# A change to a kernel

A Trainium2 kernel in raw Bass. Each change is traced through the code before it is run; then its result is given, and at the end why.

## The inputs

From the reference program:

~~~python
kernel_name = 'mk_conv_preact_d2_conv_nhwc1024_r4_ba72b6'
~~~

The reference program's inputs, by name, type and shape:

~~~text
x: float32 [8, 16, 16, 256]
L0_conv_w_qkv0: float32 [256, 768]
L0_conv_w_out0: float32 [256, 256]
L0_conv_w_qkv1: float32 [256, 768]
L0_conv_w_out1: float32 [256, 256]
L1_conv_Wq: float32 [256, 256]
L1_conv_bq: float32 [256]
L1_conv_Wk: float32 [256, 256]
L1_conv_bk: float32 [256]
L1_conv_Wv: float32 [256, 256]
L1_conv_bv: float32 [256]
L1_conv_Wo: float32 [256, 256]
L1_conv_bo: float32 [256]
L1_conv_sigma: float32 [1]
~~~

## The kernel

This version passes the check below. Parts that the changes do not touch are left out, as marked.

~~~python
import concourse.bass as bass
from concourse import mybir
from contextlib import ExitStack
FP32 = mybir.dt.float32
FP32R = mybir.dt.float32r
INT32 = mybir.dt.int32
ALU = mybir.AluOpType
ACT = mybir.ActivationFunctionType
AX = mybir.AxisListType
BATCHES, SIDE, DIM = 8, 16, 256
TOKENS = SIDE * SIDE
P = 128
TT = TOKENS // P
CC = DIM // P
# ... lines 15 to 35 left out
def build(nc, x, w_qkv0, w_out0, w_qkv1, w_out1, wq, bq, wk, bk, wv, bv, wo, bo, sigma, out):
    with ExitStack() as ctx:
        def sb(name, shape, dt=FP32):
            return ctx.enter_context(nc.sbuf_tensor(name, shape, dt))
        def sem(name):
            return ctx.enter_context(nc.semaphore(name))
# ... lines 42 to 92 left out
        rstd, nbias = [t[:, 0, :] for t in coef], [t[:, 1, :] for t in coef]
        xn = [sb(f"xn{k}", [P, CC, TOKENS]) for k in range(2)]
# ... lines 95 to 128 left out
        bank = [ctx.enter_context(nc.psum_tensor(f"bank{i}", [P, 512], FP32)) for i in range(8)]
# ... lines 130 to 134 left out
        late_s_bank, late_at_bank, late_pv_bank = [bank[0], bank[2]], bank[0], bank[5]
        last_s_bank, last_at_bank, last_pv_bank = [bank[3], bank[4]], [bank[2], bank[6]], [bank[7], bank[3]]
        o_last = o_even[:, :, :, :].rearrange("p h m a -> p (h m a)").rearrange("p (c n) -> p c n", c=CC)
        t_last, vp_last, at_last, y_last, x1b_last = x_in, x_res, q[:, 0, :, :], q[:, 1, :, :], k_v[:, 0, 0, :, :]
        attn_last, exp_col_last, log_col_last = wl1[:, 0, :, :], wl1[:, 1, :, :], wl1[:, 2, :, :]
        exp_row_last, log_row_last = wl1[:, 3, :, 0:P], wl1[:, 3, :, P:2 * P]
        t_late, vp_late, at_late = [wqkv_in[:, i // CC, i % CC, 0:2 * DIM].rearrange("p (c n) -> p c n", c=CC) for i in range(3)]
        proj_bank, q_bank = [bank[0], bank[2], bank[4], bank[5]], [bank[7], bank[0]]
        norm_bank = [bank[1], bank[6]]
        first_bank = [bank[0], bank[3]]
        fold_bank, values_fold_bank, first_q_bank = bank[7], bank[1], bank[7]
        xt_first = attn
        vp_banks, at_bank, pv_bank = [bank[6], bank[7]], bank[7], bank[1]
        x_loaded, x_half_loaded, stored = sem("x_loaded"), sem("x_half_loaded"), sem("stored")
        w_loaded = [sem(f"w_loaded{i}") for i in range(2)]
        qk_loaded, first_half_ready = sem("qk_loaded"), sem("first_half_ready")
        wout_loaded, l1_loaded, bias_loaded = sem("wout_loaded"), sem("l1_loaded"), sem("bias_loaded")
        iota_done, const_step, consts_ready = sem("iota_done"), sem("const_step"), sem("consts_ready")
        blank_ready = sem("blank_ready")
        head_ready = sem("head_ready")
        w_hi_done, w_split = sem("w_hi_done"), sem("w_split")
        fold_ready, fold_hi_done, fold_split = sem("fold_ready"), sem("fold_hi_done"), sem("fold_split")
        wot_ready, wot_done, bias_step = sem("wot_ready"), sem("wot_done"), sem("bias_step")
        r_split = sem("r_split")
        xt_ready = [sem(f"xt_ready{k}") for k in range(2)]
        norm_step = [sem(f"norm_step{k}") for k in range(2)]
        mv_cleared = sem("mv_cleared")
        var_ready = [sem(f"var_ready{k}") for k in range(2)]
        rstd_ready = [sem(f"rstd_ready{k}") for k in range(2)]
        coef_ready = [sem(f"coef_ready{k}") for k in range(2)]
        xn_ready = [sem(f"xn_ready{k}") for k in range(2)]
        xn_hi_done = [sem(f"xn_hi_done{k}") for k in range(2)]
        xn_split = [sem(f"xn_split{k}") for k in range(2)]
        res_loaded, turned = sem("res_loaded"), sem("turned")
        kv_proj, kv_taken = sem("kv_proj"), sem("kv_taken")
        v_cleared, v_placed = sem("v_cleared"), [sem(f"v_placed{axis}") for axis in range(2)]
        q_proj, q_taken = sem("q_proj"), sem("q_taken")
        pe_waited = sem("pe_waited")
        kv_ready, o_ready = sem("kv_ready"), sem("o_ready")
        kv_masked, kv_masked_act = sem("kv_masked"), sem("kv_masked_act")
        o_even_done, o_done, ot_ready = sem("o_even_done"), sem("o_done"), sem("ot_ready")
        o_hi_done, o_lo_done = sem("o_hi_done"), sem("o_lo_done")
        y_ready, x1_ready, x1b_ready = sem("y_ready"), sem("x1_ready"), sem("x1b_ready")
        t_ready, t_hi_done, t_lo_done = sem("t_ready"), sem("t_hi_done"), sem("t_lo_done")
        row_done = sem("row_done")
        vp_ready, vp_hi_done, vp_lo_done = sem("vp_ready"), sem("vp_hi_done"), sem("vp_lo_done")
        s_ready, logits_done, max_ready = sem("s_ready"), sem("logits_done"), sem("max_ready")
        exp_done, sums_inverted = sem("exp_done"), sem("sums_inverted")
        soft_step, attn_ready = sem("soft_step"), sem("attn_ready")
        at_ready, at_hi_done, at_lo_done = sem("at_ready"), sem("at_hi_done"), sem("at_lo_done")
        pv_ready, out_ready = sem("pv_ready"), sem("out_ready")
        last_o_taken = sem("last_o_taken")
        late_t_taken, late_v_taken, late_at_taken = sem("late_t_taken"), sem("late_v_taken"), sem("late_at_taken")
        late_max, late_exp, late_inverse, half_stored = sem("late_max"), sem("late_exp"), sem("late_inverse"), sem("half_stored")
        x1_half, last_norm, last_hi, last_split = sem("x1_half"), sem("last_norm"), sem("last_hi"), sem("last_split")
        last_t_ready, last_t_taken, last_v_taken = sem("last_t_ready"), sem("last_t_taken"), sem("last_v_taken")
        last_logits, last_max, last_exp, last_inverse = sem("last_logits"), sem("last_max"), sem("last_exp"), sem("last_inverse")
        last_scaled, last_weights_ready = sem("last_scaled"), sem("last_weights_ready")
        last_at_ready, last_at_taken, last_pv_ready, last_y_ready = (sem("last_at_ready"), sem("last_at_taken"),
                                                                     sem("last_pv_ready"), sem("last_y_ready"))
        x_dram = x.rearrange("b h w d -> b (h w) d")
        out_dram = out.rearrange("b h w d -> b (h w) d")
# ... lines 197 to 257 left out
        def _(pool):
# ... lines 259 to 261 left out
            def turn(b):
# ... lines 263 to 265 left out
                for c in range(CC):
                    pool.tensor_tensor(xt_lo[:, c, :].rearrange("p (w h) -> p w h", w=SIDE), by_axis(xn[0][:, c, :], 0),
# ... lines 268 to 285 left out
            def add_bias(b):
                pool.wait_ge(x1_ready, b + 1)
                pool.wait_ge(out_ready, b)
                for t in range(TT):
                    last = pool.tensor_tensor(x1b[:, t, :], x1[:, t, :], bias_out[:, :], ALU.add)
# ... lines 291 to 299 left out
            def weights(b):
                pool.wait_ge(sums_inverted, b + 1)
                pool.tensor_tensor(attn[:, :, :], exp_col[:, :, :], inv_sum[:, 1, :].unsqueeze(2).broadcast_to([P, TT, TOKENS]), ALU.mult)
                pool.tensor_tensor(row_weights[:, :, :], exp_row[:, :, :], inv_sum[:, 0, :].unsqueeze(2).broadcast_to([P, TT, P]),
                                   ALU.mult).then_inc(soft_step, 1)
                pool.wait_ge(soft_step, b + 1)
                for t in range(TT):
                    own = attn[:, t, t * P:(t + 1) * P]
                    last = pool.tensor_tensor(own, row_weights[:, t, :], own, ALU.add)
# ... lines 309 to 315 left out
            add_bias(0)
            with pool.Fori(1, LAST - 1) as b:
                batch(b, True)
            batch(LAST - 1, False)
            pool.wait_ge(x1_ready, BATCHES)
            for t in range(TT):
                last = pool.tensor_tensor(x1b_last[:, t, :], x1[:, t, :], bias_out[:, :], ALU.add)
            last.then_inc(x1b_ready, 1)
            inverse_root(1, LAST)
            for t in range(TT):
                pool.wait_ge(late_inverse, t + 1)
                pool.tensor_tensor(attn[:, t, :], exp_col[:, t, :], inv_sum[:, 1, t:t + 1].broadcast_to([P, TOKENS]), ALU.mult)
                pool.tensor_tensor(row_weights[:, t, :], exp_row[:, t, :], inv_sum[:, 0, t:t + 1].broadcast_to([P, P]), ALU.mult
                                   ).then_inc(soft_step, 1)
                pool.wait_ge(soft_step, LAST + t)
                own = attn[:, t, t * P:(t + 1) * P]
                last = pool.tensor_tensor(own, row_weights[:, t, :], own, ALU.add)
            last.then_inc(attn_ready, 1)
        @block.scalar
        def _(act):
            act.dma_start(x_in[:, 1, :], x_dram[0, P:TOKENS, :]).then_inc(x_half_loaded, 16)
            act.dma_start(wl1[:, 1, :, :], wk.rearrange("(c p) n -> p c n", p=P)).then_inc(qk_loaded, 16)
            for axis, w in ((1, w_qkv1), (0, w_qkv0)):
                act.dma_start(wqkv_in[:, axis, 1, :], w[P:DIM, :]).then_inc(w_loaded[axis], 16)
            act.dma_start(wl1[:, 2, :, :], wv.rearrange("(c p) n -> p c n", p=P)).then_inc(l1_loaded, 16)
            act.dma_start(wout_in[:, 1, :, :], w_out1.rearrange("(c p) n -> p c n", p=P)).then_inc(wout_loaded, 16)
            def normalise(k, b):
                act.wait_ge(coef_ready[k], b + 1)
                act.wait_ge(xn_split[k], b - 1 if k == 0 else b)
                if k == 0:
                    act.wait_ge(turned, b)
                for c in range(CC):
                    last = act.activation(xn[k][:, c, :], norm_bank[k][:, c * TOKENS:(c + 1) * TOKENS], ACT.Identity,
                                          bias=nbias[k][:, c:c + 1], scale=rstd[k][:, c:c + 1])
                last.then_inc(xn_ready[k], 1)
            def take_kv(b, i):
                axis, t = tile_of(i)
                src = proj_bank[i]
                act.wait_ge(kv_proj, TILES * b + i + 1)
                act.activation(k_v[:, axis, t, :, :].rearrange("p i d -> p (i d)"), src[:, :], ACT.Copy).then_inc(kv_taken, 1)
            def place_rest(b):
                act.wait_ge(kv_taken, TILES * (b + 1))
                for s in range(BY_SYNC, SEQS):
                    tokens = slice(s * SIDE, (s + 1) * SIDE)
                    act.dma_start(v_wide[tokens, 0, :, s % NEAR, :], k_v[tokens, 0, :, 1, :]).then_inc(v_placed[0], 16)
            def take_q(b, i, scale=1.0, bank=None):
                act.wait_ge(q_proj, 2 * b + i + 1)
                act.activation(q[:, 1 - i, :, :].rearrange("p c n -> p (c n)"), (bank or q_bank[i])[:, :], ACT.Copy, scale=scale).then_inc(q_taken, 1)
            def mask_kv(b, axis):
                act.wait_ge(kv_ready, 2 * b + 2 - axis)
                for head in range(FOUR // HEAD):
                    own = slice(head % 2 * HEAD, (head % 2 + 1) * HEAD)
                    last = act.activation(kv[axis][:, 1, :, :, :, head // 2, own].rearrange("p t c s e -> p (t c s) e"),
                                          kv_bank[1][:, :].rearrange("p (a e) -> p a e", e=PAIR)[:, :, own], ACT.Copy,
                                          scale=head_scale[:, head:head + 1])
                last.then_inc(kv_masked_act, 1)
            def take_even(b, axis):
                act.wait_ge(o_ready, 2 * b + 2 - axis)
                for r in range(HALVES):
                    src = qkv_bank[r][:, :].rearrange("p (m s a) -> p m s a", m=TT * CC, s=2)
                    act.activation(o_even[:, r, :, :], src[:, :, 0, :], ACT.Copy, scale=parity[:, 0:1]).then_inc(o_even_done, 1)
            def split_o(b, axis, banks=ot_bank):
                act.wait_ge(ot_ready, 2 * b + 2 - axis)
                for c in range(CC):
                    last = act.activation(by_axis(o_hi[:, axis, c, :], axis),
                                          banks[1 - axis][:, c * TOKENS:(c + 1) * TOKENS].rearrange("p (s i) -> p s i", s=SIDE), ACT.Copy)
                last.then_inc(o_hi_done, 1)
# ... lines 383 to 391 left out
            def high_t(b):
                act.wait_ge(t_ready, b + 1)
                for c in range(CC):
                    last = act.activation(t_hi[:, c, :], t_bank[:, c * TOKENS:(c + 1) * TOKENS], ACT.Identity, bias=c1[:, c:c + 1])
                last.then_inc(t_hi_done, 1)
            def high_values(b, t):
                act.wait_ge(vp_ready, TT * b + t + 1)
                act.activation(vp_hi[:, t, :], vp_banks[t][:, 0:DIM], ACT.Copy).then_inc(vp_hi_done, 1)
            def attention(b):
                take_even(b, 1)
                high_t(b - 1)
                high_values(b - 1, 0)
                mask_kv(b, 0)
                high_values(b - 1, 1)
                take_even(b, 0)
                split_o(b, 1)
                take_kv(b + 1, 0)
                take_kv(b + 1, 1)
                split_o(b, 0)
                exponentials(b - 1, 0)
                exponentials(b - 1, 1)
                take_q(b + 1, 0)
            def project(b, far):
                if far:
                    normalise(0, b + 2)
                take_kv(b + 1, 2)
                take_kv(b + 1, 3)
                split_attn(b - 1)
# ... lines 420 to 426 stand in the diff
                act.activation(wqkv_hi[:, axis, :, 0:DIM], wqkv_in[:, axis, :, 0:DIM], ACT.Copy, scale=DIM ** -0.5)
            def high_kv(axis):
                act.activation(wqkv_hi[:, axis, :, DIM:3 * DIM], wqkv_in[:, axis, :, DIM:3 * DIM], ACT.Copy).then_inc(w_hi_done, 1)
            act.wait_ge(const_step, 1)
            act.activation(head_f[:, :], head_i[:, :], ACT.Copy).then_inc(head_ready, 1)
            def normalise_first():
                act.wait_ge(coef_ready[0], 1)
                act.activation(xn[0][:, 0, :], first_bank[0][:, 0:TOKENS], ACT.Identity,
                               bias=nbias[0][:, 0:1], scale=rstd[0][:, 0:1]).then_inc(xn_ready[0], 1)
            def place_first():
                act.wait_ge(v_cleared, 2)
                act.wait_ge(kv_taken, TT)
                for s in range(NEAR):
                    tokens = slice(s * SIDE, (s + 1) * SIDE)
                    act.dma_start(v_wide[tokens, 1, :, s % NEAR, :], k_v[tokens, 1, :, 1, :]).then_inc(v_placed[1], 16)
            def high_out():
                act.wait_ge(wout_loaded, 32)
                act.activation(wout_hi[:, :, :, :].rearrange("p a c n -> p (a c n)"),
                               wout_in[:, :, :, :].rearrange("p a c n -> p (a c n)"), ACT.Copy).then_inc(w_hi_done, 1)
            def high_fold(dst, step, src=y_bank):
                act.wait_ge(fold_ready, step)
                act.activation(dst[:, :, 0:DIM], src[:, :].rearrange("p (c n) -> p c n", c=CC), ACT.Copy).then_inc(fold_hi_done, 1)
            normalise_first()
            high_q(1)
            high_kv(1)
            high_q(0)
            high_kv(0)
            take_kv(0, 0)
            take_kv(0, 1)
            high_fold(g_hi, 1)
            place_first()
            take_kv(0, 2)
            take_kv(0, 3)
            act.wait_ge(kv_taken, TILES)
            for s in range(SEQS - FEW, SEQS):
                tokens = slice(s * SIDE, (s + 1) * SIDE)
                act.dma_start(v_wide[tokens, 0, :, s % NEAR, :], k_v[tokens, 0, :, 1, :]).then_inc(v_placed[0], 16)
            act.wait_ge(consts_ready, 2)
            take_q(0, 0, DIM ** -0.5, first_q_bank)
            mask_kv(0, 1)
            take_q(0, 1, DIM ** -0.5, first_q_bank)
            high_out()
            take_even(0, 1)
            mask_kv(0, 0)
            normalise(0, 1)
            take_even(0, 0)
            split_o(0, 1)
            take_kv(1, 0)
            take_q(1, 0)
            take_kv(1, 1)
            split_o(0, 0)
            take_kv(1, 2)
            normalise(0, 2)
            take_kv(1, 3)
# ... lines 481 to 487 stand in the diff
            attention(LAST - 1)
            project(LAST - 1, False)
            take_even(LAST, 1)
            mask_kv(LAST, 0)
            split_o(LAST, 1, [bank[0], None])
            act.wait_ge(t_ready, LAST)
            for c in range(CC):
                last = act.activation(t_late[:, c, :], t_bank[:, c * TOKENS:(c + 1) * TOKENS], ACT.Identity, bias=c1[:, c:c + 1])
            last.then_inc(late_t_taken, 1)
            take_even(LAST, 0)
            act.wait_ge(ot_ready, 2 * BATCHES)
            act.activation(by_axis(o_last[:, 0, :], 0), bank[3][:, 0:TOKENS].rearrange("p (s i) -> p s i", s=SIDE), ACT.Copy
                           ).then_inc(last_o_taken, 1)
            for t in range(TT):
                act.wait_ge(vp_ready, TT * (LAST - 1) + t + 1)
                act.activation(vp_late[:, t, :], vp_banks[t][:, 0:DIM], ACT.Copy).then_inc(late_v_taken, 1)
            act.wait_ge(coef_ready[1], BATCHES)
            act.wait_ge(s_ready, TT * LAST)
            act.activation(xn[1][:, 0, :], last_x_bank[0][:, 0:TOKENS], ACT.Identity, bias=nbias[1][:, 0:1], scale=rstd[1][:, 0:1]
                           ).then_inc(last_norm, 1)
            act.wait_ge(last_norm, 1)
            act.activation(xn_hi[1][:, 0, :], xn[1][:, 0, :], ACT.Copy).then_inc(last_hi, 1)
            def late_exponentials(t):
                act.wait_ge(late_max, t + 1)
                act.activation(exp_row[:, t, :], log_row[:, t, :], ACT.Exp, bias=neg_max[:, 0, t:t + 1], accum_out=exp_sum[:, 0, t:t + 1])
                act.activation(exp_col[:, t, :], log_col[:, t, :], ACT.Exp, bias=neg_max[:, 1, t:t + 1], accum_out=exp_sum[:, 1, t:t + 1]
                               ).then_inc(late_exp, 1)
            def take_last_values(t):
# ... lines 516 to 540 left out
        def _(dve):
# ... lines 542 to 560 left out
            def statistics(k, b, banks=None):
                banks = banks or [norm_bank[k]] * CC
                dve.wait_ge(xt_ready[k], b + 1)
                for c in range(CC):
                    last = dve.bn_stats(moments[k][:, c, :], banks[c][:, c * TOKENS:(c + 1) * TOKENS])
                last.then_inc(norm_step[k], 1)
                dve.wait_ge(norm_step[k], STEPS * b + 1)
                dve.memset(gate[:, :], 0.0)
                for c in range(CC):
                    last = dve.bn_aggr(mv[k][:, :, c], moments[k][:, c, :])
                last.then_inc(norm_step[k], 1)
            def group_variance(k, b):
                dve.wait_ge(norm_step[k], STEPS * b + 2)
                dve.transpose(turned_mv[k][:, 0:2, :], mv[k][:, :, :]).then_inc(norm_step[k], 1)
                dve.wait_ge(norm_step[k], STEPS * b + 3)
                dve.tensor_reduce(group_sum[k][:, :], turned_mv[k][:, 0, :].rearrange("p (g i) -> p g i", g=GROUPS), AX.X, ALU.add
                                  ).then_inc(norm_step[k], 1)
                dve.wait_ge(norm_step[k], STEPS * b + 4)
                dve.scalar_tensor_tensor(off_mean[k][:, :].rearrange("p (g i) -> p g i", g=GROUPS),
                                         group_sum[k][:, :].unsqueeze(2).broadcast_to([P, GROUPS, GROUP]), 1.0 / GROUP,
                                         turned_mv[k][:, 0, :].rearrange("p (g i) -> p g i", g=GROUPS), ALU.mult, ALU.subtract
                                         ).then_inc(norm_step[k], 1)
                dve.wait_ge(norm_step[k], STEPS * b + 5)
                dve.tensor_tensor(turned_mv[k][:, 2, :], off_mean[k][:, :], off_mean[k][:, :], ALU.mult).then_inc(norm_step[k], 1)
                dve.wait_ge(norm_step[k], STEPS * b + 6)
                dve.tensor_reduce(square_sum[k][:, :], turned_mv[k][:, 1:3, :].rearrange("p s (g i) -> p g s i", g=GROUPS), AX.XY, ALU.add
                                  ).then_inc(norm_step[k], 1)
                dve.wait_ge(norm_step[k], STEPS * b + 7)
                dve.tensor_scalar(var_eps[k][:, :], square_sum[k][:, :], 1.0 / GROUP, EPS, ALU.mult, ALU.add).then_inc(var_ready[k], 1)
            def coefficients(k, b):
                dve.wait_ge(rstd_ready[k], b + 1)
                dve.scalar_tensor_tensor(rstd_nbias[k][:, 1, :], group_sum[k][:, :], -1.0 / GROUP, rstd_nbias[k][:, 0, :], ALU.mult, ALU.mult
                                         ).then_inc(norm_step[k], 1)
# ... lines 594 to 599 stand in the diff
                dve.wait_ge(xn_hi_done[k], b if k == 0 else b + 1)
                dve.tensor_tensor(xn_lo[k][:, :, :], xn[k][:, :, :], xn_hi[k][:, :, :].bitcast(FP32), ALU.subtract).then_inc(xn_split[k], 1)
            def mask_kv(b, axis):
                dve.wait_ge(kv_ready, 2 * b + 2 - axis)
                for pair in range(2):
                    last = dve.tensor_tensor(kv[axis][:, 0, :, :, :, pair, :].rearrange("p t c s e -> p (t c s) e"),
                                             kv_bank[0][:, :].rearrange("p (a e) -> p a e", e=PAIR),
                                             block_mask[:, pair * PAIR:(pair + 1) * PAIR].unsqueeze(1).broadcast_to([P, TT * CC * NEAR, PAIR]),
                                             ALU.mult)
                last.then_inc(kv_masked, 1)
            def take_odd(b, axis):
                for r in range(HALVES):
                    dve.wait_ge(o_even_done, 4 * b + 2 * (1 - axis) + r + 1)
                    src = qkv_bank[r][:, :].rearrange("p (m s a) -> p m s a", m=TT * CC, s=2)
                    last = dve.scalar_tensor_tensor(
                        o_tok[:, axis, :, :].rearrange("p t (c h a) -> p (t c) h a", c=CC, h=HALVES)[:, :, r, :],
                        src[:, :, 1, :], parity[:, 1:2], o_even[:, r, :, :], ALU.mult, ALU.add)
                last.then_inc(o_done, 1)
            def split_o(b, axis, banks=ot_bank):
                dve.wait_ge(o_hi_done, 2 * b + 2 - axis)
                for c in range(CC):
                    last = dve.tensor_tensor(by_axis(o_lo[:, axis, c, :], axis),
                                             banks[1 - axis][:, c * TOKENS:(c + 1) * TOKENS].rearrange("p (s i) -> p s i", s=SIDE),
                                             by_axis(o_hi[:, axis, c, :].bitcast(FP32), axis), ALU.subtract)
                last.then_inc(o_lo_done, 1)
            def logits(b, t, s_bank):
                dve.wait_ge(row_done, TT * (b + 1))
                dve.wait_ge(s_ready, TT * (b + 1))
                dve.scalar_tensor_tensor(log_row[:, t, :], s_bank[:, t * TOKENS + t * P:t * TOKENS + (t + 1) * P],
                                         row_term[:, t:t + 1], row_mask[:, :], ALU.add, ALU.add)
                dve.scalar_tensor_tensor(log_col[:, t, :], s_bank[:, t * TOKENS:(t + 1) * TOKENS],
                                         row_term[:, t:t + 1], col_mask[:, t, :], ALU.add, ALU.add).then_inc(logits_done, 1)
# ... lines 632 to 639 left out
            def final_sum(b, src=pv_bank):
# ... lines 641 to 643 left out
                dve.tensor_tensor(y_out[:, :, :].rearrange("p t d -> p (t d)"), src[:, :],
                                  x1b[:, :, :].rearrange("p t d -> p (t d)"), ALU.add).then_inc(out_ready, 1)
# ... lines 646 to 648 left out
            def low_t(b):
                dve.wait_ge(t_hi_done, b + 1)
                for c in range(CC):
                    last = dve.scalar_tensor_tensor(t_lo[:, c, :], t_bank[:, c * TOKENS:(c + 1) * TOKENS], c1[:, c:c + 1],
                                                    t_hi[:, c, :].bitcast(FP32), ALU.add, ALU.subtract)
                last.then_inc(t_lo_done, 1)
            def low_values(b, t):
                dve.wait_ge(vp_hi_done, TT * b + t + 1)
                dve.tensor_scalar(row_term[:, t:t + 1], vp_banks[t][:, DIM:DIM + 1], s0[:, :], None, ALU.add).then_inc(row_done, 1)
                dve.tensor_tensor(vp_lo[:, t, :], vp_banks[t][:, 0:DIM], vp_hi[:, t, :].bitcast(FP32), ALU.subtract
                                  ).then_inc(vp_lo_done, 1)
            def attention(b, far):
                take_odd(b, 1)
                low_t(b - 1)
                low_values(b - 1, 0)
                mask_kv(b, 0)
                low_values(b - 1, 1)
                logits(b - 1, 0, y_bank)
                logits(b - 1, 1, y_bank)
                take_odd(b, 0)
                split_o(b, 1)
                maxima(b - 1)
                if far:
                    statistics(0, b + 2)
                split_o(b, 0)
                if far:
                    group_variance(0, b + 2)
            def add_residual(b):
                dve.wait_ge(y_ready, b + 1)
                dve.wait_ge(res_loaded, 16 * (b + 1))
                dve.wait_ge(x1b_ready, b)
                dve.tensor_tensor(x1[:, :, :].rearrange("p t d -> p (t d)"), y_bank[:, :],
                                  x_res[:, :, :].rearrange("p t d -> p (t d)"), ALU.add).then_inc(x1_ready, 1)
            def project(b, far):
                invert_sums(b - 1)
                add_residual(b)
                if far:
                    coefficients(0, b + 2)
                statistics(1, b)
# ... lines 688 to 693 stand in the diff
                if far:
                    dve.wait_ge(q_proj, 2 * (b + 1) + 1)
                    split_xn(0, b + 2)
            def low_qkv(axis):
                dve.wait_ge(w_hi_done, 2 - axis)
                dve.scalar_tensor_tensor(wqkv_lo[:, axis, :, 0:DIM], wqkv_in[:, axis, :, 0:DIM], DIM ** -0.5,
                                         wqkv_hi[:, axis, :, 0:DIM].bitcast(FP32), ALU.mult, ALU.subtract)
                dve.tensor_tensor(wqkv_lo[:, axis, :, DIM:3 * DIM], wqkv_in[:, axis, :, DIM:3 * DIM],
                                  wqkv_hi[:, axis, :, DIM:3 * DIM].bitcast(FP32), ALU.subtract).then_inc(w_split, 1)
            def low_out():
                dve.wait_ge(w_hi_done, 3)
                dve.tensor_tensor(wout_lo[:, :, :, :].rearrange("p a c n -> p (a c n)"), wout_in[:, :, :, :].rearrange("p a c n -> p (a c n)"),
                                  wout_hi[:, :, :, :].rearrange("p a c n -> p (a c n)").bitcast(FP32), ALU.subtract).then_inc(w_split, 1)
            def low_fold(lo, hi, step, src=y_bank):
                dve.wait_ge(fold_hi_done, step)
                dve.tensor_tensor(lo[:, :, 0:DIM], src[:, :].rearrange("p (c n) -> p c n", c=CC),
                                  hi[:, :, 0:DIM].bitcast(FP32), ALU.subtract).then_inc(fold_split, 1)
            def take_wo():
                dve.wait_ge(wot_ready, 1)
                dve.tensor_copy(wo_t[:, :, :].rearrange("p c n -> p (c n)"), y_bank[:, :]).then_inc(wot_done, 1)
            def take_columns():
                dve.wait_ge(fold_ready, 2)
                const(dve.tensor_copy(r_col[:, :], fold_bank[:, DIM:DIM + CC]))
                dve.tensor_copy(c1[:, :], fold_bank[:, DIM + CC:DIM + 2 * CC]).then_inc(bias_step, 1)
                dve.tensor_copy(s0[:, :], fold_bank[:, DIM + 2 * CC:DIM + 2 * CC + 1]).then_inc(bias_step, 1)
                dve.tensor_tensor(bias_out[:, :], fold_bank[:, 0:DIM], bo_row[:, :], ALU.add).then_inc(bias_step, 1)
            def low_values_weights():
                dve.tensor_copy(wvo_hi[:, :, DIM:WIDE], r_col[:, :].unsqueeze(2).broadcast_to([P, CC, WIDE - DIM])).then_inc(r_split, 1)
# ... lines 722 to 725 left out
            def make_mask(i):
# ... lines 727 to 729 left out
                dve.tensor_tensor(dist, dist, dist, ALU.mult)
                const(dve.tensor_scalar(outside, ji[:, across, 0:width], same, -FAR, ALU.not_equal, ALU.mult))
                const(dve.scalar_tensor_tensor(mask, dist, neg_gw[:, :], outside, ALU.mult, ALU.add))
# ... lines 733 to 740 left out
            dve.tensor_scalar(parity[:, 0:1], parity[:, 1:2], -1.0, 1.0, ALU.mult, ALU.add).then_inc(consts_ready, 1)
            coefficients(0, 0)
            dve.wait_ge(coef_ready[0], 1)
            dve.tensor_scalar(xn[0][:, 1, :], first_bank[1][:, TOKENS:2 * TOKENS], rstd[0][:, 1:2], nbias[0][:, 1:2],
                              ALU.mult, ALU.add).then_inc(first_half_ready, 1)
            dve.wait_ge(first_half_ready, 1)
            dve.wait_ge(xn_ready[0], 1)
            for c in (1, 0):
                last = dve.tensor_copy(xt_first[:, c, :].rearrange("p (w h) -> p w h", w=SIDE), by_axis(xn[0][:, c, :], 0))
            last.then_inc(turned, 1)
            low_qkv(1)
            low_qkv(0)
            low_fold(g_lo, g_hi, 1)
            dve.wait_ge(bias_loaded, 5 * 16)
            dve.memset(scratch[:, 0, 0:P], 1.0).then_inc(bias_step, 1)
            dve.wait_ge(bias_step, 1)
            for c in range(CC):
                dve.tensor_scalar(bq_rep[:, c, :], scratch[:, 0, 0:P], bias_in[:, 0, c:c + 1], None, ALU.mult)
                last = dve.tensor_scalar(bv2_rep[:, c, :], scratch[:, 0, 0:P], bias_in[:, 2, c:c + 1], 2.0, ALU.mult, ALU.mult)
            last.then_inc(bias_step, 1)
            dve.wait_ge(bias_step, 2)
            const(dve.tensor_tensor(neg_gw[:, :], sig[:, :], sig[:, :], ALU.mult))
            const(dve.tensor_scalar(neg_gw[:, :], neg_gw[:, :], -2.0, None, ALU.mult))
            dve.reciprocal(neg_gw[:, :], neg_gw[:, :])
            for t in range(TT):
                last = dve.tensor_scalar(hcol[:, t:t + 1], pi[:, 1:2], float(t * SIDE // TT), None, ALU.add)
            const(last)
            masks = [(row_mask[:, :], P, 2, pi[:, 2:3], 1, pi[:, 1:2])]
            masks += [(col_mask[:, t, :], TOKENS, 1, hcol[:, t:t + 1], 2, pi[:, 2:3]) for t in range(TT)]
            make_mask(0)
            take_wo()
            make_mask(1)
            mask_kv(0, 1)
            statistics(0, 1)
            group_variance(0, 1)
            take_odd(0, 1)
            mask_kv(0, 0)
            coefficients(0, 1)
            split_xn(0, 1)
            take_odd(0, 0)
# ... lines 781 to 789 stand in the diff
            split_xn(0, 2)
            statistics(1, 0)
# ... lines 792 to 797 stand in the diff
            with dve.Fori(1, LAST - 1) as b:
                attention(b, True)
                project(b, True)
            attention(LAST - 1, False)
            project(LAST - 1, False)
            take_odd(LAST, 1)
            mask_kv(LAST, 0)
            split_o(LAST, 1, [bank[0], None])
            take_odd(LAST, 0)
            dve.wait_ge(ot_ready, 2 * BATCHES)
            dve.tensor_copy(by_axis(o_last[:, 1, :], 0), bank[4][:, TOKENS:2 * TOKENS].rearrange("p (s i) -> p s i", s=SIDE)
                            ).then_inc(last_o_taken, 1)
            def late_row_term(t):
                dve.wait_ge(late_v_taken, t + 1)
                dve.tensor_scalar(row_term[:, t:t + 1], vp_banks[t][:, DIM:DIM + 1], s0[:, :], None, ALU.add).then_inc(row_done, 1)
            def late_logits(t):
                dve.wait_ge(row_done, TT * (LAST - 1) + t + 1)
                dve.wait_ge(s_ready, TT * (LAST - 1) + t + 1)
                s_part = late_s_bank[t][:, t * TOKENS:(t + 1) * TOKENS]
                dve.scalar_tensor_tensor(log_row[:, t, :], s_part[:, t * P:(t + 1) * P], row_term[:, t:t + 1], row_mask[:, :], ALU.add, ALU.add)
                dve.scalar_tensor_tensor(log_col[:, t, :], s_part, row_term[:, t:t + 1], col_mask[:, t, :], ALU.add, ALU.add
                                         ).then_inc(logits_done, 1)
            def late_maxima(t):
                dve.wait_ge(logits_done, TT * (LAST - 1) + t + 1)
                dve.tensor_reduce(neg_max[:, 0, t:t + 1], log_row[:, t, :], AX.X, ALU.max, negate=True)
                dve.tensor_reduce(neg_max[:, 1, t:t + 1], log_col[:, t, :], AX.X, ALU.max, negate=True).then_inc(late_max, 1)
            def late_invert(t):
                dve.wait_ge(late_exp, t + 1)
                dve.reciprocal(inv_sum[:, :, t], exp_sum[:, :, t]).then_inc(late_inverse, 1)
            late_row_term(0)
            dve.wait_ge(y_ready, BATCHES)
            dve.wait_ge(res_loaded, 16 * BATCHES)
            dve.wait_ge(x1b_ready, LAST)
            for t, done in ((0, x1_half), (1, x1_ready)):
                dve.tensor_tensor(x1[:, t, :], last_y_bank[:, t * DIM:(t + 1) * DIM], x_res[:, t, :], ALU.add).then_inc(done, 1)
            statistics(1, LAST, last_x_bank)
# ... lines 834 to 840 stand in the diff
                              ALU.mult, ALU.add).then_inc(last_split, 1)
            dve.wait_ge(last_split, 1)
            dve.tensor_copy(xn_hi[1][:, 1, :], xn[1][:, 1, :]).then_inc(last_split, 1)
            dve.wait_ge(last_split, 2)
# ... lines 845 to 850 stand in the diff
            dve.wait_ge(last_t_ready, 2)
            dve.tensor_scalar(t_last[:, 1, :], last_t_bank[1][:, TOKENS:2 * TOKENS], c1[:, 1:2], None, ALU.add).then_inc(last_t_taken, 1)
            late_maxima(1)
            def last_logits_of(t):
                dve.wait_ge(last_v_taken, t + 1)
                dve.tensor_scalar(row_term[:, t:t + 1], vp_banks[t][:, DIM:DIM + 1], s0[:, :], None, ALU.add).then_inc(row_done, 1)
                dve.wait_ge(row_done, TT * LAST + t + 1)
                dve.wait_ge(s_ready, TT * LAST + t + 1)
                s_part = last_s_bank[t][:, 0:TOKENS]
                dve.scalar_tensor_tensor(log_row_last[:, t, :], s_part[:, t * P:(t + 1) * P], row_term[:, t:t + 1], row_mask[:, :],
                                         ALU.add, ALU.add).then_inc(last_logits, 1)
                dve.scalar_tensor_tensor(log_col_last[:, t, :], s_part, row_term[:, t:t + 1], col_mask[:, t, :],
                                         ALU.add, ALU.add).then_inc(last_logits, 1)
                dve.wait_ge(last_logits, 2 * t + 1)
                dve.tensor_reduce(neg_max_last[:, 0, t:t + 1], log_row_last[:, t, :], AX.X, ALU.max, negate=True)
                dve.wait_ge(last_logits, 2 * t + 2)
                dve.tensor_reduce(neg_max_last[:, 1, t:t + 1], log_col_last[:, t, :], AX.X, ALU.max, negate=True).then_inc(last_max, 1)
            last_logits_of(0)
            late_invert(1)
            last_logits_of(1)
            for t in range(TT):
                dve.wait_ge(last_exp, t + 1)
                dve.reciprocal(inv_sum_last[:, :, t], exp_sum_last[:, :, t]).then_inc(last_inverse, 1)
                dve.wait_ge(last_inverse, t + 1)
                dve.tensor_scalar(attn_last[:, t, :], exp_col_last[:, t, :], inv_sum_last[:, 1, t:t + 1], None, ALU.mult).then_inc(last_scaled, 1)
                dve.wait_ge(last_scaled, t + 1)
                own = attn_last[:, t, t * P:(t + 1) * P]
                dve.scalar_tensor_tensor(own, exp_row_last[:, t, :], inv_sum_last[:, 0, t:t + 1], own, ALU.mult, ALU.add
                                         ).then_inc(last_weights_ready, 1)
            def last_sum(t):
                dve.wait_ge(x1b_ready, BATCHES)
                dve.wait_ge(last_pv_ready, t + 1)
                dve.tensor_tensor(y_last[:, t, :], last_pv_bank[t][:, 0:DIM], x1b_last[:, t, :], ALU.add).then_inc(last_y_ready, 1)
# ... lines 884 to 887 left out
        def _(pe):
# ... lines 889 to 900 left out
            def keep_busy(count, source=ident, dst=bank[5]):
                for i in range(count):
                    pe.matmul(dst[:, (i % 4) * P:(i % 4 + 1) * P], source[:, 0:P], source[:, 0:P], start=True, stop=True)
# ... lines 904 to 1028 left out
            def fold_values(m):
                pe.wait_ge(xn_ready[0], 3)
# ... lines 1031 to 1035 left out
            def transpose_x(b):
                pe.wait_ge(x_loaded, 16 * (b + 1))
                transpose_tokens(x_in, norm_bank[0]).then_inc(xt_ready[0], 1)
# ... lines 1039 to 1060 left out
            def transpose_x1(b):
                pe.wait_ge(x1_ready, b + 1)
                transpose_tokens(x1, norm_bank[1]).then_inc(xt_ready[1], 1)
            def project(b, far):
# ... lines 1065 to 1072 left out
                if far:
                    pe.wait_ge(xn_ready[0], b + 3)
# ... lines 1075 to 1088 left out
            def fold_g(m, e):
                return pe.matmul(y_bank[:, m * DIM:(m + 1) * DIM], wl1[:, 0, e, m * P:(m + 1) * P], wl1[:, 1, e, :],
                                 start=(e == 0), stop=(e == CC - 1))
            def first_kv(i):
                axis, t = tile_of(i)
                x_first = xt_first if axis == 0 else xn[0]
                if i == 0:
                    pe.wait_ge(w_loaded[1], 32)
                    pe.wait_ge(xn_ready[0], 1)
                    pe.wait_ge(first_half_ready, 1)
                if i == TT:
                    pe.wait_ge(w_loaded[0], 32)
                    pe.wait_ge(turned, 1)
                plain(proj_bank[i][:, :], [(x_first[:, c, t * P:(t + 1) * P], wqkv_in[:, axis, c, DIM:3 * DIM]) for c in range(CC)]
                      ).then_inc(kv_proj, 1)
            def first_q(i):
                axis = 1 - i
                x_first = xt_first if axis == 0 else xn[0]
                for m in range(CC):
                    last = plain(first_q_bank[:, m * TOKENS:(m + 1) * TOKENS],
                                 [(wqkv_in[:, axis, c, m * P:(m + 1) * P], x_first[:, c, :]) for c in range(CC)])
                last.then_inc(q_proj, 1)
            pe.wait_ge(blank_ready, 1)
            keep_busy(5, scratch[:, 1, :])
            transpose_first()
            keep_busy(6)
            pe.wait_ge(qk_loaded, 2 * 16)
            for m in range(CC):
# ... lines 1117 to 1122 stand in the diff
            first_q(0)
            key_value(0, 1)
            pe.wait_ge(q_taken, 1)
            first_q(1)
            transpose_x(1)
            queries(0, 1)
            pe.wait_ge(bias_step, 2)
            pe.wait_ge(q_taken, 2)
            fold_columns(0, 0, 1)
            key_value(0, 0)
            fold_columns(1, 1, 0)
            fold_scalar()
            queries(0, 0)
            transpose_output(0, 1)
            fold_row()
            pe.wait_ge(w_split, 1)
            project_kv(1, 0)
            pe.wait_ge(bias_step, 5)
            project_q(1, 0)
            pe.wait_ge(o_lo_done, 1)
            project_kv(1, 1)
            transpose_output(0, 0)
            transpose_x(2)
            pe.wait_ge(w_split, 3)
            pe.wait_ge(fold_split, 1)
            project_out(0, 1)
            project_kv(1, 2)
            project_out(0, 0)
# ... lines 1151 to 1168 left out
            def plain_scores(t, t_plain, dst):
                for c in range(CC):
                    last = pe.matmul(dst, t_plain[:, c, t * P:(t + 1) * P], xn[1][:, c, :], start=(c == 0), stop=(c == CC - 1))
# ... lines 1172 to 1208 left out
            keep_busy(8)
# ... lines 1210 to 1238 left out
            keep_busy(4)
# ... lines 1240 to 1244 left out
            keep_busy(2)
# ... lines 1246 to 1274 left out
~~~

## The check

Each version is built for the chip and then run in the instruction-level simulator with its race detector on. The run must end, and the outputs must be finite and agree with the reference within bounds. A version can fail by a data race, a semaphore race, a deadlock, NaN or inf, wrong values, a read of memory that it has not written, or a refusal by the build. The simulator fills memory that was never written with NaN and refuses most reads of bytes that still belong to an earlier tile. The race detector takes semaphore waits and drains, with what follows from them, as order. Queue order serves between TensorE's matmuls and transposes, except in the row-tile case below; on another engine it does not order a compute instruction's write after an earlier compute instruction's read, whatever the distance. It also counts as data races, when nothing orders them, two engines on one PSUM bank and 32-partition quadrant, reads included; two matmuls from different row tiles of one tiling mode into one bank and quadrant; and two Pool instructions in which different Q7 cores both read or both write the same 16 partitions, the cores being counted from each operand's start partition. A wait on an engine's compute instruction covers its earlier compute instructions. Most reads of SBUF or PSUM bytes last written under another tensor's name are refused, padding included.

## Change 1, to the kernel above

~~~diff
--- before.py
+++ after.py
@@ -420,7 +420,6 @@
                 if not far:
                     place_rest(b + 1)
                 take_q(b + 1, 1)
-                normalise(1, b)
                 mask_kv(b + 1, 1)
             def high_q(axis):
                 act.wait_ge(w_loaded[axis], 32)
@@ -481,7 +480,6 @@
             high_fold(wvo_hi, 3, values_fold_bank)
             mask_kv(1, 1)
             take_q(1, 1)
-            normalise(1, 0)
             with act.Fori(1, LAST - 1) as b:
                 attention(b)
                 project(b, True)
@@ -594,6 +592,12 @@
                 dve.wait_ge(norm_step[k], STEPS * b + STEPS)
                 dve.transpose(coef[k][:, :, :], rstd_nbias[k][:, :, :].unsqueeze(3).broadcast_to([P, 2, GROUPS, GROUP])
                               ).then_inc(coef_ready[k], 1)
+            def normalise_x1(b):
+                dve.wait_ge(coef_ready[1], b + 1)
+                for c in range(CC):
+                    last = dve.tensor_scalar(xn[1][:, c, :], norm_bank[1][:, c * TOKENS:(c + 1) * TOKENS], rstd[1][:, c:c + 1],
+                                             nbias[1][:, c:c + 1], ALU.mult, ALU.add)
+                last.then_inc(xn_ready[1], 1)
             def split_xn(k, b):
                 dve.wait_ge(xn_ready[k], b + 1)
                 dve.tensor_copy(xn_hi[k][:, :, :], xn[k][:, :, :]).then_inc(xn_hi_done[k], 1)
@@ -688,6 +692,7 @@
                 group_variance(1, b)
                 split_attn(b - 1)
                 coefficients(1, b)
+                normalise_x1(b)
                 mask_kv(b + 1, 1)
                 split_xn(1, b)
                 final_sum(b - 1)
@@ -781,9 +786,9 @@
             take_columns()
             split_o(0, 1)
             low_out()
+            split_o(0, 0)
             statistics(0, 2)
             group_variance(0, 2)
-            split_o(0, 0)
             coefficients(0, 2)
             add_residual(0)
             dve.wait_ge(kv_proj, TILES + TT)
@@ -792,6 +797,7 @@
             group_variance(1, 0)
             make_mask(2)
             coefficients(1, 0)
+            normalise_x1(0)
             low_values_weights()
             mask_kv(1, 1)
             split_xn(1, 0)
@@ -834,7 +840,6 @@
             group_variance(1, LAST)
             late_logits(0)
             coefficients(1, LAST)
-            late_maxima(0)
             dve.wait_ge(coef_ready[1], BATCHES)
             dve.wait_ge(s_ready, TT * LAST)
             dve.tensor_scalar(xn[1][:, 1, :], last_x_bank[1][:, TOKENS:2 * TOKENS], rstd[1][:, 1:2], nbias[1][:, 1:2],
@@ -845,6 +850,7 @@
             dve.tensor_tensor(xn_lo[1][:, 1, :], xn[1][:, 1, :], xn_hi[1][:, 1, :].bitcast(FP32), ALU.subtract).then_inc(last_split, 1)
             dve.wait_ge(last_hi, 1)
             dve.tensor_tensor(xn_lo[1][:, 0, :], xn[1][:, 0, :], xn_hi[1][:, 0, :].bitcast(FP32), ALU.subtract).then_inc(last_split, 1)
+            late_maxima(0)
             late_row_term(1)
             late_logits(1)
             late_invert(0)
@@ -1117,6 +1123,7 @@
                 for e in range(CC):
                     last = fold_g(m, e)
             last.then_inc(fold_ready, 1)
+            keep_busy(8)
             for i in range(TILES):
                 first_kv(i)
             transpose_wo()
~~~

### Trace

1. Hunks in order.
   - ACT `project`: `normalise(1, b)` goes, and with it its waits on `coef_ready[1]` >= b+1 and `xn_split[1]` >= b.
   - ACT warm-up: `normalise(1, 0)` goes.
   - DVE gains `normalise_x1(b)`: it reads bank[6] and `coef[1]`, writes `xn[1]` and increments `xn_ready[1]`.
   - DVE `project` calls it after `coefficients(1, b)`.
   - DVE warm-up: `split_o(0, 0)` moves ahead of `statistics(0, 2)`.
   - DVE warm-up: `normalise_x1(0)` follows `coefficients(1, 0)`.
   - DVE tail: `late_maxima(0)` moves below the `last_split` instructions.
   - PE: `keep_busy(8)` after `fold_ready`, writing bank[5] from `ident`.

2. Counts of `xn_ready[1]`. Before, ACT incremented once for each b = 0..6; the last batch uses `last_norm`. Now DVE increments once at 0, once for each b in 1..5 and once at 6, giving 7 again. `split_xn(1, b)` waits b+1: 1 at b=0, 4 at b=3, 7 at b=6. The incrementing instruction precedes each wait on the same queue, so no cycle appears, and only one engine increments.

3. Is `xn[1]` overwritten under an earlier read, now that the `xn_split[1]` wait is gone? `split_xn(1, b-1)` reads it on DVE. `normalise_x1(b)` waits `coef_ready[1]` >= b+1, which is met by DVE's own transpose of batch b, issued later than that split. A wait on an engine's compute instruction covers its earlier compute instructions. At b=1 the value 2 can only come after split 0. The order is real, not mere queue order.

4. Operands. One PSUM input, two [P,1] fp32 SBUF scalars and an SBUF fp32 output form a legal `tensor_scalar`, as the Trainium skill's PSUM page allows VectorE one PSUM tensor input. The `coef_ready[1]` wait covers the RAW on `coef`. The next write of `coef[1]` follows waits on later `norm_step[1]` values, which cover this read.

5. Bank[6]. ACT stops reading it here; DVE's statistics already read it. ACT's `high_values(b-1, 0)` reads the same bank, but before PE's x1 transpose of b. The PE lines that next write bank[6] are left out; the `xn_ready[1]` and `xn_split[1]` increments both still follow the new read.

6. Did the ACT increment carry order to `split_xn`'s write of `xn_hi[1]` against PE's scores of b-1? In `attention(b)`, `logits(b-1, ...)` waits `s_ready` >= 2b, so those matmuls are complete before DVE reaches the new code. At b=6 the value is 12, for batches 0..5. ACT's reads of `neg_max` and `log_row` by `exponentials` are met through `invert_sums`, whose body is left out; its place is unchanged.

7. What did ACT lose? Its next `take_even(b+1, 1)` writes `o_even`, read by DVE `take_odd(b, 0)`. It waits `o_ready` >= 2b+3. PE writes the same `qkv_bank` for that product, and DVE's take had to finish reading that bank first; the PE wait itself is left out and unchanged. `high_t(b)` needs `t_ready`, which follows the DVE split of b. In the tail, ACT writes `xn[1][:, 0, :]` only after `coef_ready[1]` >= 8 and `s_ready` >= 14.

8. `split_o(0, 0)` earlier: can it hang? It waits `o_hi_done` >= 2, so ACT's `split_o(0, 0)` and `ot_ready` >= 2. PE issues `transpose_output(0, 0)` before `transpose_x(2)`, so it does not need `statistics(0, 2)`. Before it PE needs `bias_step` 5 (from `take_columns`), `w_split` 1 and `o_lo_done` 1, all earlier on DVE. ACT's `take_kv(1, 0)`, `take_q(1, 0)` and `take_kv(1, 1)` depend on those same PE steps. The wait is met.

9. `late_maxima(0)` later: DVE now waits first for `s_ready` >= 14 and `last_hi` >= 1. ACT gives `last_hi` before `late_exponentials` is even defined, hence before its first call, and itself waits `s_ready` 14 there. So neither value depends on `late_max`. Logits 0 remain intact until `late_maxima(0)`, since none of the instructions it moves below writes `log_row` or `log_col`.

10. `keep_busy(8)`: does bank[5] hold the live g fold? `y_bank`'s definition is left out. However `first_kv(3)` writes `proj_bank[3]`, bank[5], with no wait on `fold_hi_done`, while ACT reads g from `y_bank` only after two `take_kv` calls. In passing code `y_bank` therefore cannot be bank[5]. Nobody reads bank[5] before `first_kv(3)` restarts it with the usual plain product. `ident` already serves `keep_busy(6)`; the slices 0..511 fit one bank.

11. Warm-up `normalise_x1(0)` no longer follows ACT's `high_fold(wvo_hi, 3, ...)`. A left-out alias of `xn[1]` or `xn_hi[1]` with fold data would matter; the printed lines give `xn1` its own allocation and show no such alias. `low_values_weights` now runs after it, but no printed input of the normalisation depends on that.

12. Nothing printed fails. The riskiest access is the new DVE write of `xn[1]`, closed by `dve.wait_ge(coef_ready[1], b + 1)`. Residual risk lies in unseen warm-up aliases and PE waits. The forecast is a pass.

Verdict before the run: it passes the check (chance of passing: 83 in 100).

### Result

The version passed the check.

## Why change 1 passed

A near version failed with a data race:

~~~text
PsumBankConflict: PSUM bank conflict (core 0): Activation READ(bank6) and the earlier DVE READ(bank6) both use PSUM bank 6, partitions 0-31, and nothing orders them: the earlier instruction is DVE instruction #122 and engine Activation is only synchronized with DVE instructions through #121.
[cut]
~~~

From that version to this one (the hunks that bear on the fault; one other is left out):

~~~diff
--- before.py
+++ after.py
@@ -346,5 +345,5 @@
                 if k == 0:
                     act.wait_ge(turned, b)
-                for c in range(CC if k == 0 else 1):
+                for c in range(CC):
                     last = act.activation(xn[k][:, c, :], norm_bank[k][:, c * TOKENS:(c + 1) * TOKENS], ACT.Identity,
                                           bias=nbias[k][:, c:c + 1], scale=rstd[k][:, c:c + 1])
@@ -422,5 +421,4 @@
                     place_rest(b + 1)
                 take_q(b + 1, 1)
-                normalise(1, b)
                 mask_kv(b + 1, 1)
             def high_q(axis):
@@ -483,5 +481,4 @@
             mask_kv(1, 1)
             take_q(1, 1)
-            normalise(1, 0)
             with act.Fori(1, LAST - 1) as b:
                 attention(b)
@@ -596,12 +593,12 @@
                 dve.transpose(coef[k][:, :, :], rstd_nbias[k][:, :, :].unsqueeze(3).broadcast_to([P, 2, GROUPS, GROUP])
                               ).then_inc(coef_ready[k], 1)
-            def normalise_second_half(b):
+            def normalise_x1(b):
                 dve.wait_ge(coef_ready[1], b + 1)
-                dve.tensor_scalar(xn[1][:, 1, :], norm_bank[1][:, TOKENS:2 * TOKENS], rstd[1][:, 1:2], nbias[1][:, 1:2],
-                                  ALU.mult, ALU.add).then_inc(xn_second_half, 1)
+                for c in range(CC):
+                    last = dve.tensor_scalar(xn[1][:, c, :], norm_bank[1][:, c * TOKENS:(c + 1) * TOKENS], rstd[1][:, c:c + 1],
+                                             nbias[1][:, c:c + 1], ALU.mult, ALU.add)
+                last.then_inc(xn_ready[1], 1)
             def split_xn(k, b):
                 dve.wait_ge(xn_ready[k], b + 1)
-                if k == 1:
-                    dve.wait_ge(xn_second_half, b + 1)
                 dve.tensor_copy(xn_hi[k][:, :, :], xn[k][:, :, :]).then_inc(xn_hi_done[k], 1)
                 dve.wait_ge(xn_hi_done[k], b if k == 0 else b + 1)
@@ -696,5 +693,5 @@
                 split_attn(b - 1)
                 coefficients(1, b)
-                normalise_second_half(b)
+                normalise_x1(b)
                 mask_kv(b + 1, 1)
                 split_xn(1, b)
@@ -801,5 +798,5 @@
             make_mask(2)
             coefficients(1, 0)
-            normalise_second_half(0)
+            normalise_x1(0)
             low_values_weights()
             mask_kv(1, 1)
~~~

The easiest place to break is bank[6], `norm_bank[1]`. ScalarE and VectorE may not read it together on one 32-partition quadrant. The check states this rule, the message enforces it, and the Trainium skill's PSUM page measured the collision for reads on trn2, disjoint columns included.

In the near version, ACT's `normalise(1, b)` read columns 0 to 255 while DVE's `normalise_second_half(b)` read columns 256 to 511. Both waited for `coef_ready[1]` >= b+1; ACT's further wait, `xn_split[1]` >= b, covers DVE's work only through `split_xn(1, b-1)`. The message says Activation is synchronized with DVE through #121, while the conflicting read is #122. Likely #121 is the `coef` transpose that increments `coef_ready[1]`, and #122 is the second-half `tensor_scalar`, which incremented only `xn_second_half`. ACT waited for no such value.

Here `normalise(1, b)` and `normalise(1, 0)` are gone, and the loop `for c in range(CC)` in `normalise_x1` makes both reads on DVE. One engine's two reads of a PSUM bank cannot collide. `last.then_inc(xn_ready[1], 1)` follows them. ACT's next printed read of bank[6] is in `high_values`, behind `vp_ready`; the PE lines giving that order are left out. In the kernel before the change, ACT alone did the work of `normalise(1, b)`, after DVE's statistics, which the `coef_ready[1]` wait covers.

The trace in hindsight. The forecast was right. Step 5 decided the bank question: with ACT's read removed, statistics and normalisation both read bank[6] on DVE. It did not spell out that a split between the two engines would collide. Steps 3 and 6 close the overwrites, with `s_ready` >= 2b and 12 at b=6 recounted. Steps 5, 7, 10 and 11 lean on left-out PE waits, the unseen `y_bank` definition or unseen aliases. The pass settles these doubts for the simulator; a run of this version on a chip is not run.

To carry over. When normalisation work moves between ScalarE and VectorE, list every reader of the PSUM bank: two engines released by one semaphore may collide even on reads of disjoint columns.
